# A change to a kernel

A Trainium2 kernel in raw Bass. Each change is traced through the code before it is run; then its result is given, and at the end why.

## The inputs

From the reference program:

~~~python
kernel_name = 'mk_cond_seq_d2_seqx_r2_d6ee20'
~~~

The reference program's inputs, by name, type and shape:

~~~text
x: float32 [4, 1024, 512]
cond_1024: float32 [4, 512]
mask_BxSxSx11_ik0: int32 [4, 1024, 1024, 11]
L0_cond_W_self: float32 [512, 1024]
L0_cond_b_self: float32 [512]
L0_cond_w_bias: float32 [11]
L0_cond_b_bias: float32 []
L0_cond_Wq: float32 [2, 512, 512]
L0_cond_bq: float32 [2, 512]
L0_cond_Wk: float32 [2, 512, 512]
L0_cond_bk: float32 [2, 512]
L0_cond_Wout: float32 [2, 16, 32, 512]
L0_cond_bout: float32 [2, 512]
L1_cond_W_mod: float32 [512, 3072]
L1_cond_b_mod: float32 [3072]
L1_cond_W_qkv: float32 [512, 3072]
L1_cond_W_out: float32 [1024, 512]
L1_cond_b_out: float32 [512]
L1_cond_W1: float32 [512, 2048]
L1_cond_b1: float32 [2048]
L1_cond_W2: float32 [2048, 512]
L1_cond_b2: float32 [512]
~~~

## The kernel

This version passes the check below. Parts that the changes do not touch are left out, as marked.

~~~python
import numpy as np
import concourse.bass as bass
from concourse import mybir
from collections import namedtuple
from contextlib import ExitStack
F32, F32R, I32 = mybir.dt.float32, mybir.dt.float32r, mybir.dt.int32
ACT = mybir.ActivationFunctionType
ALU = mybir.AluOpType
AX = mybir.AxisListType
P = 128
B, S, F = 4, 1024, 512
KC = F // P
BT = S // P
GT = 512 // P
H0, D0, M0, L0 = 16, 32, 20, 11
R0 = B * M0
NEG = -9000000000000000.0
HJ = 2 * M0
A0 = H0 * HJ
HC = 3
NC0 = (H0 + HC - 1) // HC
H1, D1 = 16, 64
INNER = H1 * D1
PAIRS = H1 // 2
MLP = 2048
EPS = 1e-5
def ring(ctx, nc, name, n, shape, dt):
    return [ctx.enter_context(nc.sbuf_tensor(f"{name}{i}", shape, dt)) for i in range(n)]
def over_raw(ctx, nc, name, shape, top=False):
    if top:
        raw = ctx.enter_context(nc.sbuf_tensor(name + "_raw", shape, F32, side="right"))
        return raw, nc.alloc_sbuf_tensor_at(name + "_rest", shape, F32R, offset=nc.sbuf_top)
    raw = ctx.enter_context(nc.sbuf_tensor(name + "_raw", shape, F32))
    address = nc.sbuf_base - 4 * int(np.prod(shape[1:]))
    return raw, nc.alloc_sbuf_tensor_at(name + "_rest", shape, F32R, offset=address)
def over(nc, name, place, at, shape, dt):
    return nc.alloc_sbuf_tensor_at(name, shape, dt, offset=place + at)
def banks(ctx, nc, name, n, cols=512):
    return [ctx.enter_context(nc.psum_tensor(f"{name}{i}", [P, cols], F32)) for i in range(n)]
def sems(ctx, nc, prefix, names):
    handles = [nc.alloc_semaphore(prefix + "_" + n) for n in names.split()]
    def clear():
        numbers = sorted(h.num for h in handles)
        for low in [n for n in numbers if n - 1 not in numbers]:
            high = low
            while high in numbers:
                high += 1
            nc.gpsimd.sem_clear(range(low, high))
        for h in handles:
            nc.release_semaphore(h)
    ctx.callback(clear)
# ... lines 52 to 61 stand in the diff
        place = nc.sbuf_base
        ws_t = sb("ws_t", [P, 2 * KC, F])
        wk = sb("wk", [P, 2, KC, F])
        wo = sb("wo", [P, 2, KC, F])
        assert nc.sbuf_base - place == 4 * KC * (2 * KC * GC + F)
# ... lines 67 to 105 stand in the diff
        for h in w_mod_in:
            ctx.callback(nc.gpsimd.sem_clear, h)
        block = ctx.enter_context(nc.Block(no_gpsimd_drain=True))
        def piece(n):
# ... lines 110 to 129 stand in the diff
                        sp.wait_ge(ev, 8 * ic + 4 * half + 4)
                        sp.dma_start(gp[part, :, :, ic, half * A0 // 2:(half + 1) * A0 // 2].rearrange("b p n -> p b n"),
                                     src[:, :, half * H0 // 2:(half + 1) * H0 // 2].rearrange("p b h d m -> p b (h d m)")
# ... lines 133 to 139 stand in the diff
        @block.scalar
        def _(act):
# ... lines 142 to 155 stand in the diff
                act.activation(sf_t[:, n, :], ps[n][:, 0:R0], ACT.Identity, bias=bs[:, n:n + 1]).then_inc(sf_copied, 1)
            for n in range(8 * KC):
                act.wait_ge(g_done, n + 1)
                act.copy(g_high[:, n // 8, n % 8, :], ps[n % 4][:, 0:GC]).then_inc(g_rounded, 1)
            for n in range(8 * KC):
                j = piece(n)
                act.wait_ge(gp_done, n + 1)
                if n >= 8 and n % 4 == 0:
                    act.wait_ge(gh_out[n // 4 % 2], 16 * (n // 8))
                act.copy(gh[:, :, 4 * (j % 4):4 * (j % 4) + 4, j // 4, :].rearrange("p b h m -> p h b m"),
                         ps[n % 4][:, 0:GC].rearrange("p (h b m) -> p h b m", h=4, b=B)).then_inc(gh_rounded, 1)
        @block.gpsimd
        def _(pool):
            pool.memset(ident[:], 0.0).then_inc(id_ready, 1)
# ... lines 170 to 229 stand in the diff
                    pe.wait_ge(kb_written, 4 * (dc - 3))
                for k in range(KC):
# ... lines 232 to 242 stand in the diff
                    pe.wait_ge(g_rest_done, n - 3)
# ... lines 244 to 259 stand in the diff
                if n >= 4:
                    pe.wait_ge(gl_done, n - 3)
                for m, (w, g) in enumerate(((ws_rest, g_high), (ws_high, g_rest), (ws_high, g_high))):
                    for k in range(KC):
# ... lines 264 to 274 stand in the diff
                        mm.then_inc(gates_done, 1)
        @block.vector
        def _(dve):
            dve.wait_ge(x_in, 16 * 2 * B)
            dve.reduce_sum(rsum[:, 0:1], xkv[:, 0:F], axis=AX.X).then_inc(dve_step, 1)
            dve.wait_ge(dve_step, 1)
            dve.tensor_scalar(rsum[:, 1:2], rsum[:, 0:1], 0.0, None, ALU.not_equal).then_inc(dve_step, 1)
            dve.wait_ge(dve_step, 2)
            dve.tensor_scalar(xkv[:, F:2 * F], xkv[:, F:2 * F], rsum[:, 1:2], None, ALU.mult).then_inc(dve_step, 2)
            dve.wait_ge(xt_done, 1)
            for hf in range(2):
                dve.tensor_copy(vcq_t[:, hf * 4:hf * 4 + 4, :],
# ... lines 287 to 306 stand in the diff
                    rows = slice(D0 * h, D0 * h + D0)
                    dve.tensor_scalar(kb[rows, dc, h * R0:(h + 1) * R0], ps[dc % 4][rows, 0:R0], bk[rows, dc:dc + 1],
                                      float(1.0 / np.sqrt(D0)), ALU.add, ALU.mult).then_inc(kb_written, 1)
            for d in range(2):
                dve.wait_ge(pn_done, d + 1)
                dve.tensor_copy(pns[:, d, :], ps[6 + d][0:R0, :]).then_inc(pn_copied, 1)
            for n in range(8 * KC):
# ... lines 314 to 328 stand in the diff
                if n >= 8 and n % 4 == 0:
                    dve.wait_ge(gl_out[n // 4 % 2], 16 * (n // 8))
                dst = slice(4 * (j % 4), 4 * (j % 4) + 4)
                for b in range(B):
                    i = dve.tensor_tensor(
                        gl[:, b, dst, j // 4, :],
# ... lines 335 to 352 stand in the diff
def graph_attention(nc, t, ident, mod_t, gp, cg, pn, y, wqk, wqk_raw, x_first):
    TT = 2 * BT
    HW = A0 // 2
    WN = [(c, h) for c in range(KC) for h in range(2)]
    W0 = 8
    TAB_AT = 5
    LN0 = 10
    Z0 = LN0 + GT + 2
    def w_part(w, n):
        return w[:, WN[n][0], WN[n][1] * INNER:(WN[n][1] + 1) * INNER]
    with ExitStack() as ctx:
        def sb(name, shape, dt=F32):
            return ctx.enter_context(nc.sbuf_tensor("a_" + name, shape, dt))
        stage = sb("stage", [P, KC, F])
        wsh, wsl = sb("wsh", [P, KC, F], F32R), sb("wsl", [P, KC, F], F32R)
        gh = ring(ctx, nc, "a_gh", 2, [P, KC, A0], F32R)
        gl = ring(ctx, nc, "a_gl", 2, [P, KC, A0], F32R)
        c4 = ring(ctx, nc, "a_c4", 2, [P, F + A0], F32R)
        bd = ring(ctx, nc, "a_bd", 2, [HC * HJ, NC0, HC * D0], F32)
        wrow = sb("wrow", [P, L0 + 1])
        x5 = ring(ctx, nc, "a_x5", 4, [P, (KC + 1) * P], F32)
        xh = ring(ctx, nc, "a_xh", 2, [P, (KC + 1) * P], F32R)
        xl = ring(ctx, nc, "a_xl", 2, [P, KC * P], F32R)
        adj = ring(ctx, nc, "a_adj", 2, [P, L0, HJ], I32)
        prod = sb("prod", [P, L0, HJ])
        sm = ring(ctx, nc, "a_sm", 2, [P, 4, HJ], F32)
        rs = sb("rs", [P, 2])
        x_copy = sb("x_copy", [P, F])
        st, mv = sb("st", [P, GT, 6]), sb("mv", [P, GT, 2])
        ve, half, rstd = sb("ve", [P, GT]), sb("half", [P, GT]), sb("rstd", [P, GT])
        zn, xm = sb("zn", [P, F]), sb("xm", [P, KC, P])
        lg = ring(ctx, nc, "a_lg", 2, [P, 2 * H0, M0], F32)
        mx = sb("mx", [P, 2 * H0])
        dn = sb("dn", [P, 2 * H0])
        wt = sb("wt", [HC * HJ, NC0, P])
        yo = ring(ctx, nc, "a_yo", 2, [P, F], F32)
        po = banks(ctx, nc, "a_po", 2)
        pa = banks(ctx, nc, "a_pa", 1, 1024)[0]
        px = banks(ctx, nc, "a_px", 2)
        pw = banks(ctx, nc, "a_pw", 2)
        (st_in, ws_done, zeros_set, dve_step, rs_done, xt_done, xh_copied, xl_done, o_done, a_done, adj_used, lg_done,
         sub_done, exp_done, p_done, wt_done, wt_copied, pv_done, relu_done, y_done, x_free, w_in) = sems(
            ctx, nc, "graph", "st_in ws_done zeros_set dve_step rs_done xt_done xh_copied xl_done o_done a_done adj_used lg_done sub_done "
            "exp_done p_done wt_done wt_copied pv_done relu_done y_done x_free w_in")
        x_in = sems(ctx, nc, "graph", " ".join("x_in%d" % i for i in range(4)))
        wqk_in, wqk_rounded = sems(ctx, nc, "graph", "wqk_in wqk_rounded")
        (rows_in, half_set, stats_done, aggr_done, var_ready, rstd_ready, z_done, zt_done, xm_done, first_rounded, first_split) = sems(
            ctx, nc, "graph", "rows_in half_set stats_done aggr_done var_ready rstd_ready z_done zt_done xm_done first_rounded first_split")
        sum_done, prod_done, prod_read = sems(ctx, nc, "graph", "sum_done prod_done prod_read")
        adj_in = sems(ctx, nc, "graph", " ".join("adj_in%d" % i for i in range(2)))
        tab_in = sems(ctx, nc, "graph", " ".join("tab_in%d" % i for i in range(2)))
        y_out = sems(ctx, nc, "graph", " ".join("y_out%d" % i for i in range(2)))
# ... lines 405 to 408 left out
        def tables(queue, b):
# ... lines 410 to 416 left out
            for part in range(2):
                for r, row in enumerate((b, B)):
                    dst = c4[k][2 * part + r:2 * part + r + 1, :].bitcast(F32)
                    queue.dma_start(dst[:, 0:F], cg[part, row:row + 1, B * A0:]).then_inc(tab_in[k], 16)
                    queue.dma_start(dst[:, F:], cg[part, row:row + 1, b * A0:(b + 1) * A0]).then_inc(tab_in[k], 16)
            for h in range(HC):
                for d in range(2):
                    n = (H0 - h + HC - 1) // HC
# ... lines 425 to 430 left out
        def _(sp):
            sp.dma_start(wrow[:, 0:L0], t["w_bias"].rearrange("(a n) -> a n", a=1).to_broadcast([P, L0])).then_inc(w_in, 16)
            sp.dma_start(wrow[:, L0:L0 + 1], t["b_bias"].rearrange("(a n) -> a n", a=1).to_broadcast([P, 1])).then_inc(w_in, 16)
# ... lines 434 to 436 left out
            def turn(i):
                for j in range(TT):
# ... lines 439 to 442 left out
                    sp.dma_start(x5s(j)[:, 0:F], t["x"][bass.ds(i * (TT * P) + j * P, P), :]).then_inc(x_in[j % 4], 16)
# ... lines 444 to 446 left out
                    if k == 1:
                        sp.dma_start(stage[:], t["ws_t"].rearrange("(k p) n -> p k n", p=P)[:, 0:KC, :]).then_inc(st_in, 16)
                    if k % BT == TAB_AT and k // BT + 1 < B:
                        tables(sp, k // BT + 1)
# ... lines 451 to 465 left out
        def _(pool):
# ... lines 467 to 476 left out
            for k in range(B * BT):
                pool.wait_ge(relu_done, k + 1)
                pool.tensor_tensor(yo[k % 2][:], yo[k % 2][:], x5s(k)[:, 0:F], ALU.add).then_inc(y_done, 1)
# ... lines 480 to 486 left out
        def _(act):
            def x_rounded(k):
                act.wait_ge(xt_done, k + 1)
# ... lines 490 to 505 left out
            def row_sum(k):
                act.wait_ge(x_in[k % 4], 16 * (k // 4 + 1))
                act.activation(x_copy[:], x5s(k)[:, 0:F], ACT.Copy, accum_out=rs[:, k % 2:k % 2 + 1]).then_inc(sum_done, 1)
            def weighted(k):
                act.wait_ge(adj_in[k % 2], 16 * (k // 2 + 1))
                if k == 0:
                    act.wait_ge(w_in, 32)
# ... lines 513 to 517 left out
            def modulate(n):
# ... lines 519 to 521 left out
                for c in range(KC):
                    i = act.activation(xm[:, c, :], px[0][:, c * P:(c + 1) * P], ACT.Identity,
                                       bias=mod_t[:, 0, c:c + 1], scale=mod_t[:, 0, KC + c:KC + c + 1])
                i.then_inc(xm_done, 1)
            n = B * BT
            tables(act, 0)
# ... lines 528 to 553 left out
        def _(pe):
            def z_transposes(k, n):
                pe.wait_ge(xl_done, k + 1)
                pe.wait_ge(z_done, n + 1)
                for c in range(KC):
                    mm = pe.transpose(px[0][:, c * P:(c + 1) * P], zn[:, c * P:(c + 1) * P], ident[:])
                mm.then_inc(zt_done, 1)
            def transposes(k):
# ... lines 562 to 567 left out
                for c in range(KC):
                    pe.transpose(px[0][:, c * P:(c + 1) * P], x5s(k)[:, c * P:(c + 1) * P], ident[:])
                pe.transpose(px[1][:, 0:P], x5s(k)[:, F:], ident[:]).then_inc(xt_done, 1)
            def product(out, xa, w, const):
# ... lines 572 to 575 left out
                for n, (lhs, rhs) in enumerate(ops):
                    mm = pe.matmul(out, lhs, rhs, start=(n == 0), stop=(n == len(ops) - 1))
                return mm
            def logits(k):
# ... lines 580 to 587 left out
                for n in range(2):
                    cols = slice(n * HW, (n + 1) * HW)
                    w = (gh[u][:, :, cols], gl[u][:, :, cols])
# ... lines 591 to 598 left out
            def weights(k):
# ... lines 600 to 603 left out
                for c in range(NC0):
                    n = min(HC * HJ, A0 - c * HC * HJ)
                    mm = pe.transpose(pw[c // 4][0:n, (c % 4) * P:(c % 4 + 1) * P], w[:, c * HC * HJ:c * HC * HJ + n], ident[:])
                mm.then_inc(wt_done, 1)
            def values(k):
                u = (k // BT) % 2
                pe.wait_ge(wt_copied, k + 1)
                for c in range(NC0):
                    hs = min(HC, H0 - c * HC)
                    mm = pe.matmul(po[k % 2][:, c * HC * D0:c * HC * D0 + hs * D0], wt[0:hs * HJ, c, :],
                                   bd[u][0:hs * HJ, c, 0:hs * D0], start=False, stop=True, skip_group_check=True)
# ... lines 615 to 631 left out
        def _(dve):
            steps = [0]
            def link(ins):
                steps[0] += 1
                ins.then_inc(dve_step, 1)
                dve.wait_ge(dve_step, steps[0])
            dve.sem_inc(adj_used, 2)
            dve.wait_ge(w_in, 32)
            def flag(k):
# ... lines 641 to 643 left out
                dve.tensor_scalar(x5s(k)[:, F:F + 3:2], rs[:, k % 2:k % 2 + 1].to_broadcast([P, 2]), 0.0, None,
                                  ALU.not_equal).then_inc(rs_done, 1)
            def x_rest(k):
                dve.wait_ge(xh_copied, k + 1)
                dve.tensor_tensor(xl[k % 2][:], px[0][:], xh[k % 2][:, 0:F], ALU.subtract).then_inc(xl_done, 1)
            def bias(k):
# ... lines 650 to 656 left out
                i = dve.scalar_tensor_tensor(out=s[:, 3, :], in0=s[:, 0, :], scalar=wrow[:, L0:L0 + 1], in1=s[:, 2, :],
                                             op0=ALU.add, op1=ALU.add)
                link(i)
                dve.sem_inc(adj_used, 1)
            def first_rows(k):
# ... lines 662 to 665 left out
                if k == LN0 + GT:
# ... lines 667 to 671 left out
                    dve.tensor_scalar(ve[:], mv[:, :, 1], EPS, None, ALU.add).then_inc(var_ready, 1)
# ... lines 673 to 675 left out
                if n:
                    cols = slice((n - 1) * P, n * P)
                    dve.wait_ge(xm_done, n)
                    dve.tensor_copy(x_first[0][:, :, cols], xm[:]).then_inc(first_rounded, 1)
                    dve.wait_ge(first_rounded, n)
                    dve.tensor_tensor(x_first[1][:, :, cols], xm[:], x_first[0][:, :, cols], ALU.subtract).then_inc(first_split, 1)
                if n < GT:
# ... lines 683 to 686 left out
                    dve.tensor_scalar(zn[:], stage[:, n, :], mv[:, n, 0:1], rstd[:, n:n + 1],
                                      ALU.subtract, ALU.mult).then_inc(z_done, 1)
            def softmax(k):
# ... lines 690 to 693 left out
                for n in range(2):
                    i = dve.tensor_tensor(
                        z[:, n * H0:(n + 1) * H0, :].rearrange("p (h d) m -> p h (d m)", d=2),
                        pa[:, n * 512:n * 512 + HW].rearrange("p (h j) -> p h j", j=HJ),
                        sm[k % 2][:, 3:4, :].to_broadcast([P, H0 // 2, HJ]), ALU.add)
                steps[0] += 1
                i.then_inc(dve_step, 1)
                dve.wait_ge(dve_step, steps[0])
                dve.sem_inc(lg_done, 1)
                link(dve.reduce_max(mx[:], z[:], axis=AX.X))
                dve.tensor_tensor(z[:], z[:], mx[:].unsqueeze(2).to_broadcast([P, 2 * H0, M0]),
                                  ALU.subtract).then_inc(sub_done, 1)
# ... lines 706 to 728 left out
            dve.tensor_tensor(wsl[:], stage[:], wsh[:], ALU.subtract).then_inc(ws_done, 2)
            for k in range(n):
                softmax(k)
def norm_statistics(dve, rows, stats, mean_var, var_eps, sem, base, var_ready, loaded=()):
# ... lines 733 to 743 left out
    dve.tensor_scalar(var_eps[:], mean_var[:, :, 1], EPS, None, ALU.add).then_inc(var_ready, 1)
def projections(nc, t, ident, mod_t, y, q_t, k_t, v_n, pair0, wqk, x_first):
# ... lines 746 to 748 left out
    with ExitStack() as ctx:
        def sb(name, shape, dt=F32):
            return ctx.enter_context(nc.sbuf_tensor("p_" + name, shape, dt))
# ... lines 752 to 768 left out
        (w_split, ln_step, half_set, var_ready, rstd_ready, z_done, t_done, xm_done, rounded, x_split,
         mb_done, m_done, qk_done, v_done, w_rounded, qk_free, v_free) = sems(
            ctx, nc, "proj", "w_split ln_step half_set var_ready rstd_ready z_done t_done xm_done rounded x_split mb_done "
            "m_done qk_done v_done w_rounded qk_free v_free")
        w_in, ones_set = sems(ctx, nc, "proj", "w_in ones_set")
        pair_in, pair_rounded = sems(ctx, nc, "proj", "pair_in pair_rounded")
        y_in = sems(ctx, nc, "proj", "y_in0 y_in1")
        qk_out = sems(ctx, nc, "proj", " ".join("qk_out%d" % i for i in range(4)))
        v_out = sems(ctx, nc, "proj", "v_out0 v_out1")
        block = ctx.enter_context(nc.Block(no_gpsimd_drain=True))
        @block.sync
        def _(sp):
# ... lines 781 to 784 left out
            sp.dma_start(wv_raw[:], t["w_qkv"].rearrange("(k p) n -> p k n", p=P)[:, :, 2 * INNER:]
                         ).then_inc(w_in, 16)
# ... lines 787 to 798 left out
            def turn(b, last):
                for hf in range(2):
# ... lines 801 to 803 left out
                    for n in range(NQK):
                        dst = q_t if n < PAIRS else k_t
# ... lines 806 to 826 left out
        def _(pool):
            pool.memset(half[:], -0.5).then_inc(half_set, 1)
            pool.memset(ones[:], 1.0).then_inc(ones_set, 1)
            pool.wait_ge(half_set, 1)
            pool.wait_ge(ones_set, 1)
# ... lines 832 to 835 left out
            pool.wait_ge(w_in, 16)
            one = ones[:].to_broadcast([P, INNER])
            for c in range(KC):
                pool.tensor_tensor(wvh[:, c, :], wv_raw[:, c, :], one, ALU.mult).then_inc(w_rounded, 1)
                pool.wait_ge(w_rounded, c + 1)
                pool.tensor_tensor(wvl[:, c, :], wv_raw[:, c, :], wvh[:, c, :], ALU.subtract).then_inc(w_split, 1)
# ... lines 842 to 870 left out
        def _(pe):
# ... lines 872 to 883 left out
            def turn(b, last):
                for hf in range(2):
                    g = b * 2 + hf
                    pe.wait_ge(x_split, g * GT + GT + 2)
                    for n in range(NM):
# ... lines 889 to 900 left out
                        else:
# ... lines 902 to 904 left out
                            cols = slice((m % 2) * 512, (m % 2 + 1) * 512)
# ... lines 906 to 912 left out
        def _(dve):
# ... lines 914 to 919 left out
            def normed(g, hf, n):
                dve.wait_ge(t_done, g * GT + n + 1)
                dve.tensor_scalar(z[n % 2][:], yt[hf][:, n, :], mv[:, n, 0:1], rstd[:, n:n + 1],
                                  ALU.subtract, ALU.mult).then_inc(z_done, 1)
            def split(g, hf, n):
                cols = slice(n * P, (n + 1) * P)
                dve.wait_ge(xm_done, g * GT + n + 1 + 2)
                dve.tensor_copy(xh[hf][:, :, cols], xm[n % 2][:]).then_inc(rounded, 1)
                dve.wait_ge(rounded, g * GT + n + 1)
                dve.tensor_tensor(xl[hf][:, :, cols], xm[n % 2][:], xh[hf][:, :, cols], ALU.subtract).then_inc(x_split, 1)
# ... lines 930 to 963 left out
def attention(nc, block, chain, t, ident, q_t, k_t, v_n, pair0, inv, o_t, wo, wo_raw, o_first, o_first_raw, last_ot, last_rb):
# ... lines 965 to 975 left out
    with ExitStack() as ctx:
        def sb(name, shape, dt=F32):
            return ctx.enter_context(nc.sbuf_tensor("b_" + name, shape, dt))
# ... lines 979 to 992 left out
        ps = banks(ctx, nc, "b_ps", 2, 1024)
# ... lines 994 to 996 left out
        (q_in, ones_set, raw_used, rounded, qk_ready, s_done, max_done, exp_done, inv_done, inv_turned, inv_stored, rb_in,
         t_done, av_done, o_out, o_scaled, o_stored, o_free, ri_clear) = sems(
            chain, nc, "attn", "q_in ones_set raw_used rounded qk_ready s_done max_done exp_done inv_done inv_turned inv_stored rb_in "
            "t_done av_done o_out o_scaled o_stored o_free ri_clear")
        t_out = sems(chain, nc, "attn", "t_out0 t_out1")
        t_begun, = sems(chain, nc, "attn", "t_begun")
        wo_in, next_rounded, next_split, o_first_in = sems(chain, nc, "attn", "wo_in next_rounded next_split o_first_in")
        v_in = sems(chain, nc, "attn", "v_in0 v_in1")
        @block.sync
        def _(sp):
# ... lines 1007 to 1042 left out
            sp.dma_start(wo_raw[:], t["w_out"].rearrange("(c p) f -> p c f", p=P)).then_inc(wo_in, 16)
# ... lines 1044 to 1054 left out
        def _(pool):
            pool.memset(ones[:], 1.0).then_inc(ones_set, 1)
            pool.wait_ge(ones_set, 1)
# ... lines 1058 to 1083 left out
            for m, (loaded, (high, rest), raw_) in enumerate(((wo_in, wo, wo_raw), (o_first_in, o_first, o_first_raw))):
                pool.wait_ge(loaded, 16)
                for n in range(NX):
# ... lines 1087 to 1089 left out
                    pool.tensor_tensor(rest_n, raw_n, high_n, ALU.subtract).then_inc(next_split, 1)
# ... lines 1091 to 1103 left out
        def _(act):
# ... lines 1105 to 1110 left out
            def empty(i, k):
                dst, src = moved(0, i, k, act)
                act.activation(dst, src, ACT.Copy).then_inc(t_out[0], 1)
# ... lines 1114 to 1185 left out
        def _(dve):
# ... lines 1187 to 1196 left out
            def output(i, blk):
# ... lines 1198 to 1201 left out
                cols = slice((blk % 4) * 2 * P, (blk % 4 + 1) * 2 * P)
                dve.tensor_copy(ot[(blk // 4) % 2][:, cols], po[:, (blk % 2) * 2 * P:(blk % 2 + 1) * 2 * P]).then_inc(o_out, 1)
            def empty(i, k):
                dst, src = moved(1, i, k, dve)
                dve.tensor_copy(dst, src).then_inc(t_out[1], 1)
# ... lines 1207 to 1227 left out
def output_projection(nc, block, chain, t, ident, mod_t, gates, o_t, y, y2, wo, o_first, last_ot, w1h, w1_raw, w1l, w2_raw,
                      w2_place, x_first, norm, b1, att):
    KO = INNER // P
# ... lines 1231 to 1240 left out
    with ExitStack() as ctx:
        def sb(name, shape, dt=F32):
            return ctx.enter_context(nc.sbuf_tensor("c_" + name, shape, dt))
# ... lines 1244 to 1256 left out
        (rounded, o_split, o_in, m_done, gated_done, bias_done, y_bias, y_done, w1_in, w1_rounded, w1_split, b_in) = sems(
            chain, nc, "outproj", "rounded o_split o_in m_done gated_done bias_done y_bias y_done w1_in w1_rounded w1_split b_in")
        half_set, stats_done, var_ready, rstd_ready, z_done, zt_done, xm_done, x_rounded, x_split = sems(
            chain, nc, "outproj", "half_set stats_done var_ready rstd_ready z_done zt_done xm_done x_rounded x_split")
        y_in = sems(chain, nc, "outproj", "y_in0 y_in1")
        g_in = sems(chain, nc, "outproj", "g_in0 g_in1")
        y_out = sems(chain, nc, "outproj", "y_out0 y_out1")
        w2_in = sems(chain, nc, "outproj", " ".join("w2_in%d" % i for i in range(8)))
# ... lines 1265 to 1267 left out
        def _(sp):
# ... lines 1269 to 1275 left out
            def load_gate(b):
                u = b % 2
                sp.dma_start(gate[u][:], gates[b:b + 1, 0:F].to_broadcast([P, F])).then_inc(g_in[u], 16)
                sp.dma_start(bias[u][:], t["b_out"].rearrange("(a n) -> a n", a=1).to_broadcast([P, F])).then_inc(g_in[u], 16)
# ... lines 1280 to 1319 left out
        def _(pool):
            pool.memset(half[:], -0.5).then_inc(half_set, 1)
            for g in range(NG):
# ... lines 1323 to 1328 left out
                for n in range(GT):
                    pool.tensor_tensor(yt[hf][:, n, :], yt[hf][:, n, :], bias[u][:], ALU.add).then_inc(y_bias, 1)
# ... lines 1331 to 1367 left out
        def _(pe):
# ... lines 1369 to 1372 left out
            for g in range(NG):
# ... lines 1374 to 1376 left out
                for n in range(GT):
# ... lines 1378 to 1380 left out
                    cols = slice(n * P, (n + 1) * P)
# ... lines 1382 to 1394 left out
        def _(dve):
# ... lines 1396 to 1399 left out
            def first_split(k):
                cols = slice(k * P, (k + 1) * P)
# ... lines 1402 to 1434 left out
def mlp(nc, block, chain, t, ident, mod_t, gates, y2, out, w1h, w1l, w2h, w2_raw, w2l, last_place, x_first, norm, b1, prev):
# ... lines 1436 to 1439 left out
    with ExitStack() as ctx:
        def sb(name, shape, dt=F32):
            return ctx.enter_context(nc.sbuf_tensor("d_" + name, shape, dt))
# ... lines 1443 to 1570 left out
        def _(pe):
# ... lines 1572 to 1577 left out
            def hidden(g, hf, j):
                pe.wait_ge(gelu_done, g * NH + j + 1)
                cols = slice(j * P, (j + 1) * P)
# ... lines 1581 to 1584 left out
            def back(g, j):
                pe.wait_ge(w2_split, j // 2 + 1)
                pe.wait_ge(g_split, g * NH + j + 1 + 2)
                for n in range(GT):
                    if j == 0:
                        pe.wait_ge(gated_done, g * GT + n + 1)
                    cols = slice(n * P, (n + 1) * P)
# ... lines 1592 to 1623 left out
        def _(dve):
# ... lines 1625 to 1632 left out
            def split(g, hf, n):
                cols = slice(n * P, (n + 1) * P)
# ... lines 1635 to 1696 left out
def program(nc, t, out):
# ... lines 1698 to 1701 left out
    cg = scratch("graph_cg", (2, B + 1, B * A0 + F))
# ... lines 1703 to 1710 left out
    with ExitStack() as ctx:
        ident = ctx.enter_context(nc.sbuf_tensor("ident", [P, P], F32))
        mod_t = ctx.enter_context(nc.sbuf_tensor("mod_t", [P, B, 6 * KC], F32))
# ... lines 1714 to 1726 left out
        def place(name, shape, dt=F32):
            return ctx.enter_context(nc.sbuf_tensor(name, shape, dt)), nc.sbuf_base - 4 * int(np.prod(shape[1:]))
        def right(name, shape, dt=F32):
            return ctx.enter_context(nc.sbuf_tensor(name, shape, dt, side="right"))
        KO = INNER // P
# ... lines 1732 to 1738 left out
        wo = (over(nc, "w_out_high", w2h_place, 0, [P, KO, F], F32R),
# ... lines 1740 to 1755 left out
def lay_out(x, cond_1024, mask_BxSxSx11_ik0, L0_cond_W_self, L0_cond_b_self, L0_cond_w_bias, L0_cond_b_bias,
# ... lines 1757 to 1761 left out
    cols = m[:, :M0, :, :].transpose(0, 2, 3, 1)
# ... lines 1763 to 1799 left out
~~~

## The check

Each version is built for the chip and then run in the instruction-level simulator with its race detector on. The run must end, and the outputs must be finite and agree with the reference within bounds. A version can fail by a data race, a semaphore race, a deadlock, NaN or inf, wrong values, a read of memory that it has not written, or a refusal by the build. The simulator fills memory that was never written with NaN and refuses most reads of bytes that still belong to an earlier tile.

## Change 1, to the kernel above

~~~diff
--- before.py
+++ after.py
@@ -52,10 +52,14 @@
     return handles
 def graph_tables(nc, t, ident, mod_t, gates, gp, cg, pn):
     GC = B * 4 * M0
-    MP = F // 2
-    NMOD = 6 * F // MP
-    MOD_EVERY = 2
-    GATES_AT = MOD_EVERY * NMOD + 4
+    NT = 4
+    TW = P // NT
+    MW = 6 * F // NT
+    MCOLS = ((0, 512), (512, MW - 512))
+    NMT = MW // P
+    CW = B * A0 // NT
+    MOD_AT = (2, 6, 10, 14)
+    ROWS_AT, MOD_T_AT, GATES_AT = 18, 20, 24
     with ExitStack() as ctx:
         def sb(name, shape, dt=F32):
             return ctx.enter_context(nc.sbuf_tensor("g_" + name, shape, dt))
@@ -67,39 +71,41 @@
         g_rest = nc.alloc_sbuf_tensor_at("g_g_rest", [P, KC, 2 * KC, GC], F32R, offset=place)
         ws_high = nc.alloc_sbuf_tensor_at("g_ws_high", [P, KC, F], F32R, offset=place + 4 * KC * 2 * KC * GC)
         ws_n, ws_rest = over_raw(ctx, nc, "g_ws", [P, KC, F])
-        wq = sb("wq", [P, 2, KC, F])
+        mod_place = nc.sbuf_base
+        w_mod = ring(ctx, nc, "g_w_mod", 2, [P, 6 * F], F32)
+        assert nc.sbuf_base - mod_place == 4 * 2 * 6 * F
+        wq = over(nc, "g_wq", mod_place, 0, [P, 2, KC, F], F32)
         c_t = sb("c_t", [P, KC, B])
         xkv = sb("xkv", [R0, 2 * F])
         rsum = sb("rsum", [R0, 2])
         vcq_t = sb("vcq_t", [P, 2 * KC, R0])
         bs = sb("bs", [P, KC])
         bk = sb("bk", [P, 2 * KC])
-        bq5 = sb("bq5", [P, 2 * KC, B + 1])
-        q5 = sb("q5", [P, KC, B + 1])
-        q5h, q5l = sb("q5h", [P, KC, B + 1], F32R), sb("q5l", [P, KC, B + 1], F32R)
+        bq5 = sb("bq5", [P, 2 * KC, TW])
+        q5 = sb("q5", [P, KC, TW])
         ones = sb("ones", [P, 1])
         sf_t = sb("sf_t", [P, KC, R0])
         kb = sb("kb", [P, 2 * KC, GC])
         g_high = sb("g_high", [P, KC, 2 * KC, GC], F32R)
-        cgs = sb("cgs", [B + 1, B * A0 + F])
-        cgh = sb("cgh", [B + 1, B * A0 + F], F32R)
-        cgl = sb("cgl", [B + 1, B * A0 + F], F32R)
+        cgs, cgh, cgl = sb("cgs", [P, CW]), sb("cgh", [P, CW], F32R), sb("cgl", [P, CW], F32R)
+        css, csh, csl = sb("css", [B + 1, F]), sb("csh", [B + 1, F], F32R), sb("csl", [B + 1, F], F32R)
         rowb = sb("rowb", [B + 1, 3, F])
         pns = sb("pns", [R0, 2, F])
         gh = sb("gh", [P, B, H0, 2, M0], F32R)
         gl = sb("gl", [P, B, H0, 2, M0], F32R)
-        w_mod = ring(ctx, nc, "g_w_mod", 2, [P, KC, MP], F32)
-        silu_t = sb("silu_t", [P, KC, B])
+        silu_t = sb("silu_t", [P, KC, TW])
+        mod_rows = sb("mod_rows", [P, MW])
         b_mod = sb("b_mod", [P, 6 * KC])
         gate_rows = rowb[0:B, 0:2, :]
         ps = banks(ctx, nc, "g_ps", 8)
-        (x_in, ws_in, ct_in, w_in, s_in, pool_done, dve_step, xt_done, xt_copied, sf_done, sf_copied, kh_done,
-         kb_written, g_done, g_rounded, q_done, gp_done, gh_rounded, gl_done, cg_done, cg_written, pn_done, pn_copied, out_done) = sems(
-            ctx, nc, "tables", "x_in ws_in ct_in w_in s_in pool_done dve_step xt_done xt_copied sf_done sf_copied kh_done kb_written "
-            "g_done g_rounded q_done gp_done gh_rounded gl_done cg_done cg_written pn_done pn_copied out_done")
+        (x_in, ct_in, s_in, pool_done, dve_step, xt_done, xt_copied, sf_done, sf_copied, kh_done,
+         kb_written, g_done, g_rounded, q_done, gp_done, gh_rounded, gl_done, cg_done, cg_written, css_done, rows_done, mod_rows_t, mod_rows_done, pn_done, pn_copied, out_done) = sems(
+            ctx, nc, "tables", "x_in ct_in s_in pool_done dve_step xt_done xt_copied sf_done sf_copied kh_done kb_written "
+            "g_done g_rounded q_done gp_done gh_rounded gl_done cg_done cg_written css_done rows_done mod_rows_t mod_rows_done pn_done pn_copied out_done")
         (id_ready, b_mod_in, silu_done, mod_done, mod_t_done, gates_done, gates_copied) = sems(
             ctx, nc, "tables", "id_ready b_mod_in silu_done mod_done mod_t_done gates_done gates_copied")
-        ones_set, ws_split, g_rest_done, q5_split = sems(ctx, nc, "tables", "ones_set ws_split g_rest_done q5_split")
+        ones_set, ws_split, g_rest_done = sems(ctx, nc, "tables", "ones_set ws_split g_rest_done")
+        ws_in, ws_n_in, wk_in, wq_in, wo_in = sems(ctx, nc, "tables", "ws_in ws_n_in wk_in wq_in wo_in")
         gh_out = sems(ctx, nc, "tables", "high_out0 high_out1")
         gl_out = sems(ctx, nc, "tables", "rest_out0 rest_out1")
         w_mod_in = [nc.alloc_semaphore("tables_w_mod_in%d" % i) for i in range(2)]
@@ -110,20 +116,28 @@
             return n % 2 * KC + n % 8 // 2
         @block.sync
         def _(sp):
+            ws_parts = t["ws_t"].rearrange("(k p) n -> p k n", p=P)
+            sp.dma_start(ws_t[:, KC:, :], ws_parts[:, KC:, :]).then_inc(ws_in, 16)
             for b in range(B):
                 sp.dma_start(xkv[b * M0:(b + 1) * M0, 0:F], t["x"][b * S:b * S + M0, :]).then_inc(x_in, 16)
                 sp.dma_start(xkv[b * M0:(b + 1) * M0, F:2 * F],
                              t["cond"][b:b + 1, :].to_broadcast([M0, F])).then_inc(x_in, 16)
-            sp.dma_start(ws_t[:], t["ws_t"].rearrange("(k p) n -> p k n", p=P)).then_inc(ws_in, 16)
-            sp.dma_start(wk[:], t["wk_t"].rearrange("d (k p) n -> p d k n", p=P)).then_inc(w_in, 16)
-            sp.dma_start(wq[:], t["wq"].rearrange("d (k p) n -> p d k n", p=P)).then_inc(w_in, 16)
-            sp.dma_start(ws_n[:], t["ws"].rearrange("(k p) n -> p k n", p=P)[:, :, 0:F]).then_inc(w_in, 16)
-            sp.dma_start(wo[:], t["wo_t"].rearrange("d (k p) n -> p d k n", p=P)).then_inc(w_in, 16)
+            sp.dma_start(ws_t[:, 0:KC, :], ws_parts[:, 0:KC, :]).then_inc(ws_in, 16)
+            sp.dma_start(wk[:], t["wk_t"].rearrange("d (k p) n -> p d k n", p=P)).then_inc(wk_in, 16)
+            sp.dma_start(wo[:], t["wo_t"].rearrange("d (k p) n -> p d k n", p=P)).then_inc(wo_in, 16)
+            sp.dma_start(wq[:], t["wq"].rearrange("d (k p) n -> p d k n", p=P)).then_inc(wq_in, 16)
+            sp.dma_start(ws_n[:], t["ws"].rearrange("(k p) n -> p k n", p=P)[:, :, 0:F]).then_inc(ws_n_in, 16)
             sp.wait_ge(pn_copied, 2)
             sp.dma_start(pn, pns[:]).then_inc(out_done, 16)
-            sp.wait_ge(cg_written, 12)
-            sp.dma_start(cg[0], cgh[:].bitcast(F32)).then_inc(out_done, 16)
-            sp.dma_start(cg[1], cgl[:].bitcast(F32)).then_inc(out_done, 16)
+            sp.wait_ge(css_done, 5)
+            sp.dma_start(cg[0, :, B * A0:], csh[:].bitcast(F32)).then_inc(out_done, 16)
+            sp.dma_start(cg[1, :, B * A0:], csl[:].bitcast(F32)).then_inc(out_done, 16)
+            sp.wait_ge(cg_written, 4)
+            for part, src in enumerate((cgh, cgl)):
+                for n in range(NT):
+                    sp.dma_start(cg[part, :, 0:B * A0].rearrange("r (b a) -> r b a", b=B)[:, :, n * A0 // NT:(n + 1) * A0 // NT],
+                                 src[n * TW:n * TW + B + 1, :].bitcast(F32).rearrange("r (b a) -> r b a", b=B)
+                                 ).then_inc(out_done, 16)
             for ic in range(KC):
                 for half in range(2):
                     for part, (src, ev, stored) in enumerate(((gh, gh_rounded, gh_out), (gl, gl_done, gl_out))):
@@ -133,7 +147,7 @@
                                      .bitcast(F32)).then_inc(stored[half], 16)
             sp.wait_ge(gates_copied, 2)
             sp.dma_start(gates, gate_rows.rearrange("b g f -> b (g f)")).then_inc(out_done, 16)
-            sp.wait_ge(out_done, 64)
+            sp.wait_ge(out_done, 16 * (4 + 2 * NT))
             for half in range(2):
                 sp.wait_ge(gh_out[half], 16 * KC)
                 sp.wait_ge(gl_out[half], 16 * KC)
@@ -142,14 +156,14 @@
             act.dma_start(c_t[:], t["c_t"].rearrange("(k p) b -> p k b", p=P)).then_inc(ct_in, 16)
             act.dma_start(bs[:], t["b_self"].rearrange("(k p) -> p k", p=P), allow_slow_non_contiguous=True).then_inc(s_in, 16)
             act.dma_start(bk[:], t["bk"].rearrange("d (k p) -> p (d k)", p=P), allow_slow_non_contiguous=True).then_inc(s_in, 16)
-            act.wait_ge(pool_done, 1)
+            act.wait_ge(pool_done, 2)
             act.dma_start(bq5[:, :, B], t["bq"].rearrange("d (k p) -> p (d k)", p=P), allow_slow_non_contiguous=True).then_inc(s_in, 16)
-            act.wait_ge(pool_done, 3)
+            act.wait_ge(pool_done, 4)
             act.dma_start(rowb[B:B + 1, 0, :], t["b_self"].rearrange("(a n) -> a n", a=1)).then_inc(s_in, 16)
             act.dma_start(rowb[B:B + 1, 1:3, :], t["bout"].rearrange("(a d) n -> a d n", a=1)).then_inc(s_in, 16)
             act.dma_start(b_mod[:], t["b_mod"].rearrange("(k p) -> p k", p=P), allow_slow_non_contiguous=True).then_inc(b_mod_in, 16)
             act.wait_ge(ct_in, 16)
-            act.activation(silu_t[:], c_t[:], ACT.Silu).then_inc(silu_done, 1)
+            act.activation(silu_t[:, :, 0:B], c_t[:], ACT.Silu).then_inc(silu_done, 1)
             act.wait_ge(s_in, 16 * 5)
             for n in range(KC):
                 act.wait_ge(sf_done, n + 1)
@@ -170,60 +184,60 @@
             pool.wait_ge(id_ready, 1)
             pool.affine_select(out=ident[:], in_=ident[:], compare_op=ALU.not_equal, fill=1.0, base=0,
                                pattern=[[-1, P]], channel_multiplier=1).then_inc(id_ready, 1)
+            pool.memset(silu_t[:], 0.0).then_inc(pool_done, 1)
             pool.memset(bq5[:], 0.0).then_inc(pool_done, 1)
+            pool.memset(q5[:], 0.0).then_inc(pool_done, 1)
+            pool.memset(rowb[:], 0.0).then_inc(pool_done, 1)
             pool.memset(kb[:], 0.0).then_inc(pool_done, 1)
-            pool.memset(rowb[:], 0.0).then_inc(pool_done, 1)
             pool.memset(ones[:], 1.0).then_inc(ones_set, 1)
-            pool.wait_ge(ones_set, 1)
-            pool.wait_ge(w_in, 64)
-            for m in range(NMOD):
-                if m == 2:
-                    pool.wait_ge(g_done, 1)
+            pool.wait_ge(g_done, 8 * KC)
+            for k in range(KC):
+                if k == 2:
+                    pool.wait_ge(ones_set, 1)
+                    pool.wait_ge(ws_n_in, 16)
                     pool.tensor_tensor(ws_high[:].rearrange("p k n -> p (k n)"), ws_n[:].rearrange("p k n -> p (k n)"),
                                        ones[:].to_broadcast([P, KC * F]), ALU.mult).then_inc(ws_split, 1)
                     pool.wait_ge(ws_split, 1)
                     pool.tensor_tensor(ws_rest[:], ws_n[:], ws_high[:], ALU.subtract).then_inc(ws_split, 1)
-                if m >= 2:
-                    pool.wait_ge(mod_done, m - 1)
-                pool.dma_start(w_mod[m % 2][:], t["w_mod"].rearrange("(k p) n -> p k n", p=P)[:, :, m * MP:(m + 1) * MP]
-                               ).then_inc(w_mod_in[m % 2], 16)
+                if k >= 2:
+                    pool.wait_ge(mod_done, k - 1)
+                pool.dma_start(w_mod[k % 2][:], t["w_mod"][k * P:(k + 1) * P, :]).then_inc(w_mod_in[k % 2], 16)
         @block.tensor
         def _(pe):
-            def modulation(m):
-                if m == 0:
+            def modulation(k):
+                if k == 0:
                     pe.wait_ge(silu_done, 1)
-                    pe.wait_ge(pn_copied, 1)
-                pe.wait_ge(w_mod_in[m % 2], 16 * (m // 2 + 1))
-                for c in range(MP // P):
-                    chunk = m * (MP // P) + c
-                    cols = slice(chunk * B, (chunk + 1) * B)
-                    for k in range(KC):
-                        mm = pe.matmul(ps[6][:, cols], w_mod[m % 2][:, k, c * P:(c + 1) * P], silu_t[:, k, :],
-                                       start=(chunk == 0 and k == 0), stop=(k == KC - 1), skip_group_check=True)
+                    pe.wait_ge(pn_copied, 2)
+                pe.wait_ge(w_mod_in[k % 2], 16 * (k // 2 + 1))
+                for m, (c0, width) in enumerate(MCOLS):
+                    for n in range(NT):
+                        mm = pe.matmul(ps[6 + m][n * TW:(n + 1) * TW, 0:width], silu_t[:, k, :],
+                                       w_mod[k % 2][:, n * MW + c0:n * MW + c0 + width],
+                                       start=(k == 0), stop=(k == KC - 1), skip_group_check=True)
                 mm.then_inc(mod_done, 1)
+            pe.wait_ge(ws_in, 16)
+            pe.wait_ge(ct_in, 16)
+            for k in range(KC):
+                mm = pe.matmul(ps[5][0:B, :], c_t[:, k, :], ws_t[:, KC + k, :], start=(k == 0), stop=(k == KC - 1))
+            mm.then_inc(q_done, 1)
             pe.wait_ge(id_ready, 2)
             pe.wait_ge(dve_step, 4)
             for k in range(2 * KC):
                 mm = pe.transpose(ps[k // 4][:, (k % 4) * P:(k % 4) * P + R0], xkv[:, k * P:(k + 1) * P],
                                   ident[0:R0, 0:R0])
             mm.then_inc(xt_done, 1)
-            pe.wait_ge(ws_in, 16)
-            pe.wait_ge(ct_in, 16)
-            for n in range(KC):
-                for k in range(KC):
-                    mm = pe.matmul(ps[4][:, n * B:(n + 1) * B], ws_t[:, KC + k, n * P:(n + 1) * P], c_t[:, k, :],
-                                   start=(n == 0 and k == 0), stop=(k == KC - 1), skip_group_check=True)
-            mm.then_inc(q_done, 1)
-            for k in range(KC):
-                mm = pe.matmul(ps[5][0:B, :], c_t[:, k, :], ws_t[:, KC + k, :], start=(k == 0), stop=(k == KC - 1))
-            mm.then_inc(q_done, 1)
+            pe.wait_ge(ws_in, 32)
             pe.wait_ge(xt_copied, 2)
             for n in range(KC):
                 for k in range(2 * KC):
                     mm = pe.matmul(ps[n][:, 0:R0], ws_t[:, k, n * P:(n + 1) * P], vcq_t[:, k, :],
                                    start=(k == 0), stop=(k == 2 * KC - 1))
                 mm.then_inc(sf_done, 1)
-            pe.wait_ge(w_in, 64)
+            pe.wait_ge(css_done, 3)
+            for n in range(KC):
+                mm = pe.transpose(ps[4][:, n * TW:n * TW + B], css[0:B, n * P:(n + 1) * P], ident[0:B, 0:B])
+            mm.then_inc(q_done, 1)
+            pe.wait_ge(wk_in, 16)
             pe.wait_ge(sf_copied, KC)
             for dc in range(2 * KC):
                 if dc >= 4:
@@ -232,11 +246,13 @@
                     mm = pe.matmul(ps[dc % 4][:, 0:R0], wk[:, dc // KC, k, (dc % KC) * P:(dc % KC + 1) * P],
                                    sf_t[:, k, :], start=(k == 0), stop=(k == KC - 1))
                 mm.then_inc(kh_done, 1)
+            pe.wait_ge(wo_in, 16)
             for d in range(2):
                 for k in range(KC):
                     mm = pe.matmul(ps[6 + d][0:R0, :], sf_t[:, k, :], wo[:, d, k, :], start=(k == 0), stop=(k == KC - 1))
                 mm.then_inc(pn_done, 1)
             pe.wait_ge(kb_written, 8 * KC)
+            pe.wait_ge(wq_in, 16)
             for n in range(8 * KC):
                 fc, j = n // 8, n % 8
                 if n >= 4:
@@ -244,16 +260,17 @@
                 pe.matmul(ps[n % 4][:, 0:GC], wq[:, j // KC, j % KC, fc * P:(fc + 1) * P], kb[:, j, :],
                           start=True, stop=True).then_inc(g_done, 1)
             pe.wait_ge(g_rest_done, 8 * KC)
-            pe.wait_ge(q5_split, 2)
-            pe.wait_ge(cg_written, 1)
-            for j in range(8):
-                if j >= 2:
-                    pe.wait_ge(cg_written, j)
-                for m, (q, g) in enumerate(((q5l, g_high), (q5h, g_rest), (q5h, g_high))):
+            pe.wait_ge(dve_step, 5)
+            for d in range(2):
+                for m, g in enumerate((g_rest, g_high)):
                     for k in range(KC):
-                        pe.matmul(ps[4 + j % 2][0:B + 1, 0:GC], q[:, k, :], g[:, k, j, :], start=(m == 0 and k == 0), stop=False)
-                pe.matmul(ps[4 + j % 2][0:B + 1, 0:GC], bq5[:, j, :], kb[:, j, :], start=False,
-                          stop=True).then_inc(cg_done, 1)
+                        for n in range(NT):
+                            pe.matmul(ps[4 + d][n * TW:(n + 1) * TW, 0:GC], q5[:, k, :], g[:, k, d * NT + n, :].bitcast(F32),
+                                      start=(m == 0 and k == 0), stop=False, skip_group_check=True)
+                for n in range(NT):
+                    mm = pe.matmul(ps[4 + d][n * TW:(n + 1) * TW, 0:GC], bq5[:, d * NT + n, :], kb[:, d * NT + n, :],
+                                   start=False, stop=True, skip_group_check=True)
+                mm.then_inc(cg_done, 1)
             pe.wait_ge(ws_split, 2)
             for n in range(8 * KC):
                 ic, j = n // 8, piece(n)
@@ -264,11 +281,16 @@
                         mm = pe.matmul(ps[n % 4][:, 0:GC], w[:, k, ic * P:(ic + 1) * P], g[:, k, j, :],
                                        start=(m == 0 and k == 0), stop=(m == 2 and k == KC - 1))
                 mm.then_inc(gp_done, 1)
-                if n % MOD_EVERY == 0 and n // MOD_EVERY < NMOD:
-                    modulation(n // MOD_EVERY)
+                if n in MOD_AT:
+                    modulation(MOD_AT.index(n))
+                if n == ROWS_AT:
+                    pe.wait_ge(mod_rows_done, 2)
+                    pe.wait_ge(cg_written, 2)
+                    for c in range(NMT):
+                        mm = pe.transpose(ps[4 + c // 4][:, c % 4 * P:(c % 4 + 1) * P], mod_rows[:, c * P:(c + 1) * P], ident[:])
+                    mm.then_inc(mod_rows_t, 1)
                 if n == GATES_AT:
-                    pe.wait_ge(mod_t_done, 6)
-                    pe.wait_ge(pn_copied, 2)
+                    pe.wait_ge(mod_t_done, NMT)
                     for m, part in enumerate((2, 5)):
                         for c in range(KC):
                             mm = pe.transpose(ps[6 + m][0:B, c * P:(c + 1) * P], mod_t[:, :, part * KC + c], ident[:])
@@ -287,20 +309,20 @@
                                 ps[hf][:, :].rearrange("p (k r) -> p k r", r=P)[:, :, 0:R0]).then_inc(xt_copied, 1)
             dve.wait_ge(s_in, 16 * 5)
             dve.wait_ge(q_done, 1)
-            dve.tensor_copy(q5[:, :, 0:B], ps[4][:, 0:KC * B].rearrange("p (k b) -> p k b", b=B))
-            dve.tensor_copy(q5[:, :, B], bs[:]).then_inc(dve_step, 1)
-            dve.wait_ge(dve_step, 5)
-            dve.tensor_copy(q5h[:], q5[:]).then_inc(q5_split, 1)
-            dve.wait_ge(q5_split, 1)
-            dve.tensor_tensor(q5l[:], q5[:], q5h[:], ALU.subtract).then_inc(q5_split, 1)
+            dve.tensor_tensor(rowb[:, 0, :], rowb[:, 0, :], rowb[:, 1, :], ALU.add).then_inc(css_done, 1)
+            dve.wait_ge(css_done, 1)
+            dve.tensor_tensor(css[:], rowb[:, 0, :], rowb[:, 2, :], ALU.add).then_inc(css_done, 1)
+            dve.wait_ge(css_done, 2)
+            dve.tensor_copy(css[0:B, :], ps[5][0:B, :]).then_inc(css_done, 1)
             dve.wait_ge(q_done, 2)
             dve.wait_ge(pool_done, 3)
-            dve.tensor_tensor(rowb[:, 0, :], rowb[:, 0, :], rowb[:, 1, :], ALU.add).then_inc(dve_step, 1)
-            dve.wait_ge(dve_step, 6)
-            dve.tensor_tensor(cgs[:, B * A0:], rowb[:, 0, :], rowb[:, 2, :], ALU.add).then_inc(dve_step, 1)
-            dve.wait_ge(dve_step, 7)
-            dve.tensor_copy(cgs[0:B, B * A0:], ps[5][0:B, :]).then_inc(cg_written, 1)
-            dve.wait_ge(pool_done, 2)
+            dve.tensor_copy(q5[:, :, 0:B], ps[4][:, 0:KC * TW].rearrange("p (k b) -> p k b", b=TW)[:, :, 0:B])
+            dve.tensor_copy(q5[:, :, B], bs[:]).then_inc(dve_step, 1)
+            dve.wait_ge(css_done, 3)
+            dve.tensor_copy(csh[:], css[:]).then_inc(css_done, 1)
+            dve.wait_ge(css_done, 4)
+            dve.tensor_tensor(csl[:], css[:], csh[:], ALU.subtract).then_inc(css_done, 1)
+            dve.wait_ge(pool_done, 5)
             for dc in range(2 * KC):
                 dve.wait_ge(kh_done, dc + 1)
                 for h in range(4):
@@ -314,15 +336,14 @@
                 dve.wait_ge(g_rounded, n + 1)
                 dve.tensor_tensor(g_rest[:, n // 8, n % 8, :], ps[n % 4][:, 0:GC], g_high[:, n // 8, n % 8, :],
                                   ALU.subtract).then_inc(g_rest_done, 1)
-            for j in range(8):
-                dve.wait_ge(cg_done, j + 1)
-                dst = cgs[:, 0:B * A0].rearrange("r (b h d m) -> r h d b m", b=B, h=H0, d=2)
-                dve.tensor_copy(dst[:, 4 * (j % 4):4 * (j % 4) + 4, j // 4],
-                                ps[4 + j % 2][0:B + 1, 0:GC].rearrange("r (h b m) -> r h b m", h=4, b=B)).then_inc(cg_written, 1)
-            dve.wait_ge(cg_written, 9)
+            for d in range(2):
+                dve.wait_ge(cg_done, d + 1)
+                dst = cgs[:].rearrange("r (b h d m) -> r h d b m", b=B, h=H0 // NT, d=2)
+                dve.tensor_copy(dst[:, :, d], ps[4 + d][:, 0:GC].rearrange("r (h b m) -> r h b m", h=H0 // NT, b=B)).then_inc(cg_written, 1)
+            dve.wait_ge(cg_written, 2)
             dve.tensor_copy(cgh[:], cgs[:]).then_inc(cg_written, 1)
-            dve.wait_ge(cg_written, 10)
-            dve.tensor_tensor(cgl[:], cgs[:], cgh[:], ALU.subtract).then_inc(cg_written, 2)
+            dve.wait_ge(cg_written, 3)
+            dve.tensor_tensor(cgl[:], cgs[:], cgh[:], ALU.subtract).then_inc(cg_written, 1)
             for n in range(8 * KC):
                 j = piece(n)
                 dve.wait_ge(gh_rounded, n + 1)
@@ -335,18 +356,25 @@
                         ps[n % 4][:, 0:GC].rearrange("p (h b m) -> p h b m", h=4, b=B)[:, :, b, :],
                         gh[:, b, dst, j // 4, :], ALU.subtract)
                 i.then_inc(gl_done, 1)
-                if n == MOD_EVERY * NMOD:
-                    dve.wait_ge(mod_done, NMOD)
+                if n == MOD_AT[-1] + 2:
+                    dve.wait_ge(mod_done, KC)
+                    for m, (c0, width) in enumerate(MCOLS):
+                        dve.tensor_copy(mod_rows[:, c0:c0 + width], ps[6 + m][:, 0:width]).then_inc(mod_rows_done, 1)
                     dve.wait_ge(b_mod_in, 16)
-                    for part in range(6):
+                    for part in (1, 4):
                         cs = slice(part * KC, (part + 1) * KC)
-                        dve.scalar_tensor_tensor(
-                            out=mod_t[:, :, cs].rearrange("p b c -> p c b"),
-                            in0=ps[6][:, part * KC * B:(part + 1) * KC * B].rearrange("p (c b) -> p c b", b=B),
-                            scalar=1.0 if part in (1, 4) else 0.0,
-                            in1=b_mod[:, cs].unsqueeze(2).to_broadcast([P, KC, B]),
-                            op0=ALU.add, op1=ALU.add).then_inc(mod_t_done, 1)
-                if n == GATES_AT:
+                        i = dve.tensor_scalar(b_mod[:, cs], b_mod[:, cs], 1.0, None, ALU.add)
+                    i.then_inc(dve_step, 1)
+                if n == MOD_T_AT:
+                    dve.wait_ge(mod_rows_t, 1)
+                    dve.wait_ge(dve_step, 6)
+                    for c in range(NMT):
+                        dve.tensor_tensor(
+                            mod_t[:].rearrange("p b (n c) -> p n b c", c=NMT)[:, :, :, c],
+                            ps[4 + c // 4][:, c % 4 * P:(c % 4 + 1) * P].rearrange("p (n b) -> p n b", b=TW)[:, :, 0:B],
+                            b_mod[:].rearrange("p (n c) -> p n c", c=NMT)[:, :, c:c + 1].to_broadcast([P, NT, B]),
+                            ALU.add).then_inc(mod_t_done, 1)
+                if n == GATES_AT + 2:
                     for m in range(2):
                         dve.wait_ge(gates_done, m + 1)
                         dve.tensor_copy(gate_rows[:, m, :], ps[6 + m][0:B, :]).then_inc(gates_copied, 1)
~~~

### Trace

1. The diff in order.
   - Constants: `NT = 4`, `TW = 32`, `MW = 768`, `NMT = 6`, `CW = 640`.
   - Buffers: `wq` now overlays the `w_mod` ring. `bq5`, `q5` and `silu_t` get 32 columns, `cgs/cgh/cgl` become `[P, 640]`, and `css/csh/csl` and `mod_rows` are new.
   - Semaphores: `w_in` is split into `ws_n_in, wk_in, wq_in, wo_in`; `css_done`, `rows_done`, `mod_rows_t` and `mod_rows_done` are added; `q5_split` goes.
   - sync: the `ws_t` load becomes two DMAs, both on `ws_in`; the `cg` stores change.
   - scalar: `pool_done` thresholds move and silu writes `0:B`.
   - gpsimd: new memsets, and four `w_mod` row loads.
   - tensor: q first into `ps[5]`, a transpose to `ps[4]`, column-tiled cg in `ps[4], ps[5]`, modulation in `ps[6], ps[7]`, and transposes at n = 18 and 24.
   - vector: `css`, `q5`, `cgs`, `mod_rows` and `mod_t` are rebuilt.

2. Space and overlay. Growth is about 16 KiB of ring, 3 KiB of `mod_rows`, 6 KiB of `css` and 2 KiB of small tiles. Against it go `wq`'s own 16384 bytes and three tiles of 12288 bytes cut to 2560, so the total falls. The ring is 2 * 12288 = 24576 bytes, equal to the assert. `wq` (16384 bytes) covers all of slot 0 and 4096 bytes of slot 1. Can a `w_mod` load overwrite a `wq` still in use? The pool runs `pool.wait_ge(g_done, 8 * KC)`, that is 32, before any load, and the last `wq` reader is the matmul that makes 32. The `wq` load itself was awaited by `pe.wait_ge(wq_in, 16)`. The overlay is ordered.

3. Pool counts. The memsets raise `pool_done` in the order silu_t 1, bq5 2, q5 3, rowb 4, kb 5. Scalar waits 2 before the `bq5` DMA and 4 before `rowb`; vector waits 3 for `q5` and 5 for `kb`. Each threshold names the right memset. `silu_t[:, :, 0:B]` is written after the wait for 4, so its zeros are down.

4. The `ws_t` load. Sync issues `sp.dma_start(ws_t[:, KC:, :], ws_parts[:, KC:, :]).then_inc(ws_in, 16)`, then eight `x_in` DMAs, then `sp.dma_start(ws_t[:, 0:KC, :], ws_parts[:, 0:KC, :]).then_inc(ws_in, 16)`. No `sp.wait_ge` stands anywhere between them; sync's first wait is `pn_copied`. The reader is `pe.wait_ge(ws_in, 16)`, followed at once by matmuls on `ws_t[:, KC + k, :]`, the first DMA's half. Which increments can make 16?

5. The final value is 32, with two contributions of 16. The Trainium skill's DMA page says each of up to 16 engines posts its own +1, that two DMAs in flight sharing one semaphore can satisfy a wait for the first with the second's early completions, and that completion is not FIFO per issuing engine. For example, 12 engines finishing the first load and 4 finishing the second give 16 while four shares of the upper half are still in flight.
   Does anything hold the second DMA until tensor has passed the wait? Sync waits on nothing tensor produces before issuing it. `x_in` is a separate semaphore which sync does not wait on. The wait for 16 can therefore be met by different increments, and the read of `ws_t[:, KC:, :]` is not ordered after its write. The later `pe.wait_ge(ws_in, 32)` is a full count and sound, but it comes after those matmuls.

6. The other shared DMA semaphores, for contrast. `x_in` is waited at 128 = 8 * 16, `s_in` at 80 = 5 * 16, and `out_done` at 16 * 12 for pn, two css, eight cg and gates: all full totals. `wk_in`, `wo_in`, `wq_in` and `ws_n_in` carry one DMA each. `w_mod_in[k % 2]` gets its second load only after `mod_done` k - 1, itself behind the wait for the first. Only `ws_in` has a partial wait.

7. q and css. Tensor writes `ps[5][0:B]` (`q_done` 1). Vector sums `rowb` (css_done 1, 2), copies `ps[5]` into rows 0:4 (3), and tensor transposes `css[0:B, ...]` to `ps[4]` columns 0, 32, 64, 96, 4 wide (`q_done` 2). Is there a cycle? Tensor reaches that wait after sf, which needs `xt_copied` 2, issued earlier on vector. There is none. `q5` column B comes from `bs`, with `dve_step` 5 = 4 + 1. `csh` and `csl` give 4 and 5, matching sync's wait.

8. cg. For d = 0 four column tiles write `ps[4]` partitions 0, 32, 64, 96, 32 wide. The Trainium skill's PSUM page puts a start's clearing per bank and quadrant, so the four starts do not disturb each other. Columns 5..31 of `q5` and `bq5` are zeros from memset. Vector copies `[128, 320]` into `cgs` as (b 4, h 4, d 2, m 20), and the store to `n * 160:(n + 1) * 160` with 160 = 4 * 40 matches. `cg_written` reaches 4, as sync waits.

9. Modulation. At n = 2, 6, 10, 14 each k adds into `ps[6]` (512) and `ps[7]` (256). Pool does `ws_split` at k == 2 before its `mod_done` wait, so tensor's `ws_split` wait ends. Vector at n = 16 waits `mod_done` 4 and fills `mod_rows`. Tensor at n = 18 waits for both copies and `cg_written` 2, then transposes six blocks; column n * 768 + c * 128 + p is chunk 6n + c, as `mod_t`'s `(n c)` says. Vector at n = 20 has `dve_step` 6 for the +1 on `b_mod`. Tensor at 24 waits 6, and vector at 26 reads the gates. No cycle appears and the banks are freed first.

10. Weighing. Shapes, space, overlays, PSUM and the wait graph close on the printed lines, and nothing suggests a build refusal. The one fault is the wait for `ws_in` at 16 with two loads of 16 outstanding. It stands on every schedule, since nothing orders the second increment after the wait, and it is met at tensor's first instruction. The unordered read of `ws_t` follows from it, so the expected report is a semaphore race.

Verdict before the run: it fails with a semaphore race (chance of passing: 7 in 100).

### Result

The version failed with a semaphore race.

~~~text
SemaphoreRace: SP (I-65) increments semaphore 136:tables_ws_in from 16 to 32 and is not ordered after PE (I-307)'s wait for it >= 16, which can be met by SP (I-56) (incremented it to 16) and also by this update: on hardware the wait may pass after either.
~~~

## Trying a fix

Step 5 found this fault. SP (I-56) and SP (I-65) are the upper-half and lower-half loads of `ws_t`, and PE (I-307) is `pe.wait_ge(ws_in, 16)`. The raise from 16 to 32 has no order after that wait. The lower half needs its own semaphore, which keeps the early start of q.

~~~diff
--- before.py
+++ after.py
@@ -106,5 +106,5 @@
             ctx, nc, "tables", "id_ready b_mod_in silu_done mod_done mod_t_done gates_done gates_copied")
         ones_set, ws_split, g_rest_done = sems(ctx, nc, "tables", "ones_set ws_split g_rest_done")
-        ws_in, ws_n_in, wk_in, wq_in, wo_in = sems(ctx, nc, "tables", "ws_in ws_n_in wk_in wq_in wo_in")
+        ws_in, ws_low_in, ws_n_in, wk_in, wq_in, wo_in = sems(ctx, nc, "tables", "ws_in ws_low_in ws_n_in wk_in wq_in wo_in")
         gh_out = sems(ctx, nc, "tables", "high_out0 high_out1")
         gl_out = sems(ctx, nc, "tables", "rest_out0 rest_out1")
@@ -123,5 +123,5 @@
                 sp.dma_start(xkv[b * M0:(b + 1) * M0, F:2 * F],
                              t["cond"][b:b + 1, :].to_broadcast([M0, F])).then_inc(x_in, 16)
-            sp.dma_start(ws_t[:, 0:KC, :], ws_parts[:, 0:KC, :]).then_inc(ws_in, 16)
+            sp.dma_start(ws_t[:, 0:KC, :], ws_parts[:, 0:KC, :]).then_inc(ws_low_in, 16)
             sp.dma_start(wk[:], t["wk_t"].rearrange("d (k p) n -> p d k n", p=P)).then_inc(wk_in, 16)
             sp.dma_start(wo[:], t["wo_t"].rearrange("d (k p) n -> p d k n", p=P)).then_inc(wo_in, 16)
@@ -227,5 +227,5 @@
                                   ident[0:R0, 0:R0])
             mm.then_inc(xt_done, 1)
-            pe.wait_ge(ws_in, 32)
+            pe.wait_ge(ws_low_in, 16)
             pe.wait_ge(xt_copied, 2)
             for n in range(KC):
~~~

Each half of `ws_t` now has one load and one semaphore with a full count of 16. Tensor waits for the upper half before the q matmuls and for both before the `sf` matmuls, so all reads are covered. The patch adds one handle, cleared and released by `sems`, and no new wait edge. The other shared counts hold, with `out_done` at 192. The remaining risk is a fault later in the change that this early race hid. Chance of passing: 88 in 100.

The patched version passed the check.

The pass confirms that the split count was the cause of the message, and it shows no second fault behind it in the simulator; the patched version was not run on a chip. The patch cures the fault: each half of `ws_t` has its own full count, and tensor still starts the q matmuls on the upper half alone. It gives up nothing of the change and costs one more semaphore handle.

## Why change 1 failed

The deciding rule is in the Trainium skill's DMA page: the engines of a DMA finish independently and only the full count shows that its data landed. It reports stale words on trn2 in one test program for two in-flight DMAs sharing a semaphore. A chip could therefore read stale weights here (not run). Before the change one DMA loaded all of `ws_t`, so 16 was the full count.

The trace in hindsight. The forecast before the run was right, and step 5 decided it. One sentence of step 6 is false: "Only `ws_in` has a partial wait". `w_mod_in` is waited at `16 * (k // 2 + 1)`, so first at 16 of a final 32, and `gh_out` and `gl_out`, whose partial waits step 6 leaves out, are waited at `16 * (n // 8)`, so at 16, 32 and 48 of 64. Those are ordered: each later load or store is issued only behind counts that follow the earlier wait. Step 4's "followed at once" is also not exact: `pe.wait_ge(ct_in, 16)` stands between the wait and the matmuls, but it orders neither load of `ws_t`. The other counts recomputed, such as 128, 80 and 16 * 12, hold. The pass of the patched version bears out steps 2, 7, 8 and 9 for the simulator only.

To carry over. When one DMA is split into two so that a reader can start on the first part, check whether both still increment one semaphore. If they do, something must order the second's increments after the wait for the first, or after the first's own full count.
